# A change to a kernel

A Trainium2 kernel in raw Bass for eight cores. Each change is traced through the code before it is run; then its result is given, and at the end why.

## The inputs

From the reference program:

~~~python
kernel_name = 'mk_seq_postln_d1_jaxref_1024_0dbc5d'
def setup_inputs(seed: int = 0):
    np.random.seed(seed)
    _w = jnp.asarray
    def _L0_attn_setup():
        import jax, jax.numpy as jnp
        import numpy as np
        B, L, D, H = (4, 4096, 1024, 16)
        HD = D // H
        SCALE = 1.0 / np.sqrt(HD)
        key = jax.random.key(seed)
        ks = jax.random.split(key, 6)
        x = jax.random.normal(ks[0], (B, L, D), dtype=jnp.float32)
        Wqkv_w = jax.random.normal(ks[1], (3 * D, D), dtype=jnp.float32) * (1.0 / np.sqrt(D))
        Wqkv_b = jax.random.normal(ks[2], (3 * D,), dtype=jnp.float32) * 0.02
        out_w = jax.random.normal(ks[3], (D, D), dtype=jnp.float32) * (1.0 / np.sqrt(D))
        out_b = jax.random.normal(ks[4], (D,), dtype=jnp.float32) * 0.02
        gamma_raw = jax.random.uniform(ks[5], (H,), dtype=jnp.float32, minval=0.0, maxval=2.0)
        return {'x': x, 'Wqkv_w': Wqkv_w, 'Wqkv_b': Wqkv_b, 'out_w': out_w, 'out_b': out_b, 'gamma_raw': gamma_raw}
    _L0_attn_in = _L0_attn_setup()
    def _L0_ffn_setup():
        import jax, jax.numpy as jnp
        import numpy as np
        D_IN, D_HID = (1024, 4096)
        def _ternary(key, shape):
            return jax.random.randint(key, shape, -1, 2).astype(jnp.float32)
        def _tlin(x, w, s):
            return jnp.einsum('bsi,oi->bso', x, w) * s
        key = jax.random.key(seed)
        ks = jax.random.split(key, 12)
        inv = lambda fan: 1.0 / np.sqrt(fan).astype(np.float32)
        return {'x': jax.random.normal(ks[0], (4, 2048, D_IN), dtype=jnp.float32), 'w1_w': _ternary(ks[1], (D_HID, D_IN)), 'w1_s': jax.random.uniform(ks[2], (D_HID,), dtype=jnp.float32) * inv(D_IN), 'w2_w': _ternary(ks[3], (D_HID, D_IN)), 'w2_s': jax.random.uniform(ks[4], (D_HID,), dtype=jnp.float32) * inv(D_IN), 'h1_w': _ternary(ks[5], (D_HID, D_HID)), 'h1_s': jax.random.uniform(ks[6], (D_HID,), dtype=jnp.float32) * inv(D_HID), 'h2_w': _ternary(ks[7], (D_HID, D_HID)), 'h2_s': jax.random.uniform(ks[8], (D_HID,), dtype=jnp.float32) * inv(D_HID), 'w3_w': _ternary(ks[9], (D_IN, D_HID)), 'w3_s': jax.random.uniform(ks[10], (D_IN,), dtype=jnp.float32) * inv(D_HID)}
    _L0_ffn_in = _L0_ffn_setup()
    _d = {
        "L0_attn_x": _L0_attn_in["x"],
        "L0_attn_Wqkv_w": _L0_attn_in["Wqkv_w"],
        "L0_attn_Wqkv_b": _L0_attn_in["Wqkv_b"],
        "L0_attn_out_w": _L0_attn_in["out_w"],
        "L0_attn_out_b": _L0_attn_in["out_b"],
        "L0_attn_gamma_raw": _L0_attn_in["gamma_raw"],
        "L0_ffn_w1_w": _L0_ffn_in["w1_w"],
        "L0_ffn_w1_s": _L0_ffn_in["w1_s"],
        "L0_ffn_w2_w": _L0_ffn_in["w2_w"],
        "L0_ffn_w2_s": _L0_ffn_in["w2_s"],
        "L0_ffn_h1_w": _L0_ffn_in["h1_w"],
        "L0_ffn_h1_s": _L0_ffn_in["h1_s"],
        "L0_ffn_h2_w": _L0_ffn_in["h2_w"],
        "L0_ffn_h2_s": _L0_ffn_in["h2_s"],
        "L0_ffn_w3_w": _L0_ffn_in["w3_w"],
        "L0_ffn_w3_s": _L0_ffn_in["w3_s"],
    }
    _x0 = _d["L0_attn_x"]
    _d["L0_attn_x"] = jax.random.normal(jax.random.fold_in(jax.random.key(seed), 1), (8, 2048, 1024), dtype=_x0.dtype)
    del _x0
    return _d
~~~

## The kernel

This version passes the check below. Parts that the changes do not touch are left out, as marked.

~~~python
import numpy as np
from contextlib import ExitStack
import concourse.bass as bass
import concourse.mybir as mybir
from concourse.bass_utils import run_bass_kernel_spmd
F32 = mybir.dt.float32
BF16 = mybir.dt.bfloat16
AF = mybir.ActivationFunctionType
ALU = mybir.AluOpType
D = 1024
T = 2048
H = 16
TW = 512
NW = T // TW
NCORE = 8
NCH = T // 128
CF = {}
_o = 0
for _n, _w in (("qkb", 16), ("outb", 8), ("s1", 32), ("s2", 32), ("s1h", 32), ("s2h", 32), ("s3", 8),
               ("gam", 16), ("l0125", 1), ("eps", 1), ("emat", 128), ("tri", 128), ("t1m", 128), ("cvr", 64)):
    CF[_n] = (_o, _w)
    _o += _w
NCF = _o
LEAD = (0, 1, 1, 0)
FILLS = [[(2, 1, 2, 1)] * 4,
         [(2, 2, 2, 2), (2, 2, 2, 2), (3, 2, 2, 2), (2, 2, 2, 2)],
         [(2, 2, 2, 2), (2, 2, 2, 2), (3, 2, 2, 2), (2, 2, 2, 2)],
         [(2, 2, 2, 2), (2, 2, 2, 2), (3, 2, 2, 2), (3, 2, 2, 2)]]
PRE = 24
PRE_BANK = (3, 4, 7, 0, 1, 2, 5, 6)
def q_tiles(w):
    return [("qk", w, ot) for ot in range(8)]
def k_tiles(w):
    return [("qk", w, ot) for ot in range(8, 16)]
def v_tiles(w):
    return [("v", w, i) for i in (range(8) if w == 0 else (0, 2, 4, 6, 1, 3, 5, 7))]
WFROM = (6, 1)
def u_tiles(tb):
    return [("u", tb, ot, th, wi) for i in range(WFROM[tb]) for ot in (i, i + 16) for th in range(2) for wi in range(2)]
def pair_no(tb, i):
    return i - WFROM[0] if tb == 0 else 16 - WFROM[0] + i - WFROM[1]
WORDER = (1, 7, 6, 4, 5, 2, 3)
def made(tb, i, product, w):
    return 14 * pair_no(tb, i) + 2 * WORDER.index(product) + w + 1
B22, B11, T1, T4, T3, T7, T6 = range(7)
GROUPS = [("h1", m) for m in range(16)] + [("h2", m) for m in range(16)] + [("w3", m) for m in range(4)]
NG = len(GROUPS)
PLACE = {("h1", 0): (0, 1, 2, 3, 4, 5, 6), ("h2", 0): (7, 8, 2, 3, 4, 0, 1), ("w3", 0): (5, 6, 2, 3, 4, 7, 8),
         ("h1", 1): (2, 3, 4, 5, 6, 7, 8), ("h2", 1): (0, 1, 4, 5, 6, 2, 3), ("w3", 1): (7, 8, 4, 5, 6, 0, 1)}
ROWS_AT = {0: 0, 1: 2}
PLAIN = (0, 16, 32)
NEXT = {"h1": "h2", "h2": "w3"}
def prod(tb, g, k=0):
    return tb * (NG * 7 + len(PLAIN)) + g * 7 + sum(x < g for x in PLAIN) + k
def seven(tb, g):
    return tb * (NG - len(PLAIN)) + g - sum(x < g for x in PLAIN)
PAIR_A = {0: ((2, 7), (3, 8), (1, 9)), 1: ((8, 7), (9, 2), (1, 3))}
ROUND = (0, 4, 5, 6)
def unit_of(tb, g, role):
    if role in ("A11", "A12", "A21"):
        if g == 0 and role == "A21":
            return 10
        return PAIR_A[tb][("A11", "A12", "A21").index(role)][g % 2]
    if g == 0 and role == "A22":
        return 11
    return ROUND[(g + ("A22", "S5", "S2", "S1").index(role)) % 4]
def tile_order():
    tiles = v_tiles(0) + q_tiles(0) + k_tiles(0)
    first = []
    u0 = u_tiles(0)
    for w in range(NW):
        first.append(len(tiles))
        op = [("op", w - 1, oc) for oc in range(8)]
        stat = [("lm", w - 1), ("lq", w - 1)]
        if w == 0:
            tiles += v_tiles(1) + q_tiles(1) + k_tiles(1)
        elif w + 1 < NW:
            q = q_tiles(w + 1)
            v = v_tiles(w + 1)
            tiles += q[:1] + op + q[1:] + v[:2] + stat + v[2:] + k_tiles(w + 1)
        else:
            tiles += op + u0[:8] + stat + u0[8:24]
    after = len(tiles)
    u0 = u0[24:]
    tiles += u0[:4] + [("op", 3, oc) for oc in range(8)] + u0[4:16] + [("lm", 3), ("lq", 3)] + u0[16:]
    ends = [len(tiles)]
    u1 = u_tiles(1)
    tiles += u1[:8] + [("lm", 4), ("lq", 4), ("lm", 5), ("lq", 5)] + u1[8:]
    ends.append(len(tiles))
    tiles += [("lm", 6), ("lq", 6), ("lm", 7), ("lq", 7)]
    return tiles, first, after, ends
def panel_of(tile):
    tb, ot = tile[1:3]
    return tb * 32 + 2 * (ot % 16) + ot // 16
def build():
    nc = bass.Bass("TRN2", target_bir_lowering=False)
    def din(name, shape, dtype=F32):
        return nc.dram_tensor(name, list(shape), dtype, kind="ExternalInput").ap()
    xT = din("xT", (D, T))
    wT = din("wT", (D, 3 * D))
    vb = din("vb", (128, D))
    outT = din("outT", (D, D))
    w12 = din("w12", (32, 128, 2048))
    h1p = din("h1p", (32, 128, 4096))
    h2p = din("h2p", (32, 128, 4096))
    w3p = din("w3p", (8, 128, 4096))
    cfp = din("cfp", (128, NCF))
    cbp = din("cbp", (128, 256), BF16)
    yT = nc.dram_tensor("yT", [D, T], F32, kind="ExternalOutput").ap()
    x1d = nc.dram_tensor("x1d", [128, 16384], BF16, kind="Internal").ap()
    spd = nc.dram_tensor("spd", [4, 128, 15, 1024], BF16, kind="Internal").ap()
    TILES, STEP0, AFTER, ENDS = tile_order()
    NT = len(TILES)
    AT = {t: d for d, t in enumerate(TILES)}
    RING = (6, 7, 0, 1, 2, 3, 4, 5)
    def bank_of(d):
        if d < PRE:
            return PRE_BANK[d % 8]
        if d < AFTER:
            return d % 3
        if d < ENDS[0]:
            return RING[(d - ENDS[0]) % 8]
        if d < ENDS[1]:
            return RING[(d - ENDS[0]) % 8]
        return RING[d - ENDS[1]]
    BANK = [bank_of(d) for d in range(NT)]
    USE = []
    seen = [0] * 8
    UEND = []
    for d, b in enumerate(BANK):
        if d in ENDS:
            UEND.append(list(seen))
        USE.append(seen[b])
        seen[b] += 1
    PFIRST, PLAST = {}, {}
    for d, tl in enumerate(TILES):
        if tl[0] == "u":
            PFIRST.setdefault(panel_of(tl), d)
            PLAST[panel_of(tl)] = d
    PAIRS = [d for d in range(NT) if TILES[d][0] == "u" and TILES[d][4] == 1]
    PAIRNO = {d: j for j, d in enumerate(PAIRS)}
    with ExitStack() as ctx:
        e = ctx.enter_context
        R = e(nc.sbuf_tensor("R", [128, 65536], BF16))
        X1T = e(nc.sbuf_tensor("X1T", [128, 16384], BF16))
        PB = e(nc.sbuf_tensor("PB", [128, 16384], BF16))
        MB = e(nc.sbuf_tensor("MB", [128, 512], F32))
        VR = e(nc.sbuf_tensor("VR", [128, 512], F32))
        RS = e(nc.sbuf_tensor("RS", [128, 512], F32))
        TP = e(nc.sbuf_tensor("TP", [128, 1024], BF16))
        TMPA = e(nc.sbuf_tensor("TMPA", [128, 1024], F32))
        CFS = e(nc.sbuf_tensor("CFS", [128, NCF], F32))
        CBS = e(nc.sbuf_tensor("CBS", [128, 256], BF16))
        GROW = e(nc.sbuf_tensor("GROW", [128, 16], F32))
        LOGG = e(nc.sbuf_tensor("LOGG", [128, 16], F32))
        GCC = e(nc.sbuf_tensor("GCC", [128, 16], F32))
        PS = [e(nc.psum_tensor(f"PS{i}", [128, 512], F32)) for i in range(8)]
        def sem(name):
            return e(nc.semaphore(name))
        d_cf, d_cb, d_vb, d_xr, d_out = sem("d_cf"), sem("d_cb"), sem("d_vb"), sem("d_xr"), sem("d_out")
        d_ow, d_vw = [sem("d_ow0"), sem("d_ow1")], [sem("d_vw0"), sem("d_vw1")]
        d_xv = [sem(f"d_xv{i}") for i in range(8)]
        d_q = [sem(f"d_q{i}") for i in range(4)]
        d_k = [sem(f"d_k{i}") for i in range(4)]
        d_x1 = [sem(f"d_x1{i}") for i in range(2)]
        d_x = [None, None, sem("d_x2"), sem("d_x3")]
        d_wt = [sem(f"d_wt{i}") for i in range(4)]
        d_a = {role: [sem(f"d_{role}{i}") for i in range(2)] for role in ("A11", "A12", "A21", "A22")}
        d_xs, d_xu, d_res = sem("d_xs"), sem("d_xu"), sem("d_res")
        d_sp = [sem("d_sp0"), sem("d_sp1")]
        d_rl = [sem("d_rl0"), sem("d_rl1")]
        p_pr, p_w = sem("p_pr"), sem("p_w")
        d_u = {role: [sem(f"d_u{role}{i}") for i in range(2)] for role in ("A11", "A12", "A21", "A22")}
        v_tt, v_sw, v_w, v_g, s_w, s_si = sem("v_tt"), sem("v_sw"), sem("v_w"), sem("v_g"), sem("s_w"), sem("s_si")
        v_s, v_c, v_t, v_r, v_ac, v_q = (
            sem("v_s"), sem("v_c"), sem("v_t"), sem("v_r"), sem("v_ac"), sem("v_q"))
        s_c, s_g, s_q = sem("s_c"), sem("s_g"), sem("s_q")
        p_dn, p_sc, p_tr, p_y, p_kv = sem("p_dn"), sem("p_sc"), sem("p_tr"), sem("p_y"), sem("p_kv")
        ev = [sem(f"ev{i}") for i in range(8)]
        v_tab, v_qt, v_m, v_kw, v_sg, v_st = (
            sem("v_tab"), sem("v_qt"), sem("v_m"), sem("v_kw"), sem("v_sg"), sem("v_st"))
        v_sq, v_mrs, v_ap, v_nrm = sem("v_sq"), sem("v_mrs"), sem("v_ap"), sem("v_nrm")
        s_gate, s_tab, s_y, s_sb, s_rb, s_ln, s_rs = (
            sem("s_gate"), sem("s_tab"), sem("s_y"), sem("s_sb"), sem("s_rb"), sem("s_ln"), sem("s_rs"))
        def cf(name, i=0, n=None):
            o, w = CF[name]
            return CFS[:, o + i: o + i + (w if n is None else n)]
        IDENT = CBS[:, 0:128]
        ONESM = CBS[:, 128:256]
        Ra = R[:]
        R0a, R1a = Ra[:, 0:32768], Ra[:, 32768:65536]
        R0f, R1f = R0a.bitcast(F32), R1a.bitcast(F32)
        KT = PS[7][:].bitcast(BF16)
        SC = (PS[3], PS[4])
        YB, KVB = PS[5], PS[6]
        def qw(w, c, t0=0, n=512):
            o = (w % 2) * 12288 + c * 512 + t0
            return R0a[:, o:o + n]
        def kw(w, c, t0=0, n=512):
            o = (w % 2) * 12288 + 4096 + c * 512 + t0
            return R0a[:, o:o + n]
        def vw(w, tt, i0, n):
            o = (w % 2) * 12288 + 8192 + tt * 1024 + i0
            return R0a[:, o:o + n]
        def qtil(c, i0=0, n=1024):
            o = 24576 + (c % 2) * 1024 + i0
            return R0a[:, o:o + n]
        KTW = R0a[:, 26624:27648]
        def amat(g, i0=0, n=1024):
            o = 27648 + g * 1024 + i0
            return R0a[:, o:o + n]
        def sbt(c):
            o = 29696 + (c % 2) * 512
            return R0a[:, o:o + 512]
        SF = R0f[:, 15360:15872]
        GC = R0f[:, 15872:16384]
        def yw(w, c=0, n=512):
            o = (w % 2) * 4096 + c * 512
            return R1a[:, o:o + n]
        def r1(oc, n=512):
            return R1f[:, 4096 + oc * 512: 4096 + oc * 512 + n]
        def w2(c, o, n):
            return R1a[:, 16384 + c * 1024 + o: 16384 + c * 1024 + o + n]
        def qkwt(ot, c):
            o = (ot // 8) * 8192 + c * 1024 + (ot % 8) * 128
            return PB[:, o:o + 128]
        MSK = R1f[:, 12288:14336]
        DQ = R1f[:, 14336:15360]
        WUP = R1f[:, 15360:16384]
        def xs(slot, c, n=512):
            o = slot * 4096 + c * 512
            return X1T[:, o:o + n]
        Rf = Ra.bitcast(F32)
        ONESF = CFS[:, CF["tri"][0]:CF["tri"][0] + 128]
        def place(p, i0, n):
            if p < 7:
                return Ra[:, 0:57344].rearrange("p (i q) -> p i q", q=3584)[:, i0:i0 + n, p * 512:p * 512 + 512]
            return X1T[:, (p - 7) * 8192:(p - 6) * 8192].rearrange("p (i q) -> p i q", q=512)[:, i0:i0 + n, :]
        def opnd(kind, tb, o, i):
            p = PLACE[kind, tb][o]
            a = i * 3584 + p * 512
            return Ra[:, a:a + 512] if p < 7 else X1T[:, (p - 7) * 8192 + i * 512:(p - 7) * 8192 + i * 512 + 512]
        def unit(u, o=0, n=2048):
            if u < 8:
                return PB[:, u * 2048 + o:u * 2048 + o + n]
            return Ra[:, 57344 + (u - 8) * 2048 + o:57344 + (u - 8) * 2048 + o + n]
        def unit_f(u, j):
            a = 28672 + (u - 8) * 1024 + j * 512
            return Rf[:, a:a + 512]
        XU = (2, 3, 1, 0)
        def x1(tb, th, c):
            if tb == 0:
                return xs(th, c)
            q = th * 8 + c
            return unit(XU[q // 4], (q % 4) * 512, 512)
        def r2(n, oc):
            a = ((n % 2) * 8 + oc) * 1792 + ROWS_AT[(n - 4) // 2] * 256
            return Rf[:, a:a + 512]
        def ln_row(n, oc, m=512):
            return r1(oc, m) if n < 4 else r2(n, oc)
        def ln_b(n, oc, m=512):
            return xs(n, oc, m)
        def ln_q(n, oc, m=512):
            return yw(n, oc, m)
        def mean_of(n):
            return MB[:] if n < 4 else (unit_f(8, 0), unit_f(9, 1))[n % 2]
        def var_of(n):
            return VR[:] if n < 4 else (unit_f(8, 1), unit_f(10, 0))[n % 2]
        def rstd_of(n):
            return RS[:] if n < 4 else (unit_f(9, 0), unit_f(10, 1))[n % 2]
        ACC = (VR[:], RS[:])
        ACCQ = (unit_f(11, 0), unit_f(11, 1))
        SQ = TP[:].bitcast(F32)
        PBf = PB[:].bitcast(F32)
        SQS = (SQ, PBf[:, 1024:1536], PBf[:, 1536:2048], SQ)
        LAST_ROWS = ((6, 7), (6, 3), (7, 3), (7, 7))
        EB, CB, MC = TMPA[:, 0:512], TMPA[:, 512:1024], MB[:]
        rows = Ra[:, 0:57344].rearrange("p (i q) -> p i q", q=3584)
        WBASE = (PLACE["h1", 0][T1], PLACE["h1", 1][T1])
        def ublock(tb, i, role):
            u = 4 + (2 * i + (role[1] == "2")) % 4
            return unit(u).rearrange("p (w h k) -> p w h k", w=2, h=2)[:, :, int(role[2]) - 1, :]
        def wsum(tb, i, k):
            if k == 3:
                return ublock(tb, i, "A21")
            r = {1: 2 * (i % 2), 2: 4, 4: 6}[k]
            return rows[:, r:r + 2, (WBASE[tb] + 2) * 512:(WBASE[tb] + 3) * 512]
        def tsum(tb, j):
            if tb == 0:
                return unit((0, 1, 8, 9)[j - 1]).rearrange("p (c t) -> p c t", c=4)
            if j < 4:
                return rows[:, 10:14, (WBASE[1] + j - 1) * 512:(WBASE[1] + j) * 512]
            return rows[:, 14:16, WBASE[1] * 512:WBASE[1] * 512 + 1024]
        def tchunk(tb, j, c):
            if tb == 1 and j == 4:
                return tsum(tb, 4)[:, c // 2, (c % 2) * 512:(c % 2) * 512 + 512]
            return tsum(tb, j)[:, c, :]
        def xblock(tb, name):
            th, kh = int(name[2]) - 1, int(name[1]) - 1
            return xs(th, 4 * kh, 2048) if tb == 0 else unit(XU[2 * th + kh])
        def fbuf(tb, j):
            if j >= 10:
                return (TMPA[:, 0:512], TMPA[:, 512:1024], SQ)[j - 10]
            return Rf[:, j * 1792 + WBASE[tb] * 256:j * 1792 + WBASE[tb] * 256 + 512]
        M1, M7, U2 = (0, 1), (2, 3), (4, 5)
        CW = {("21", 0): 6, ("22", 0): 7, ("11", 0): 8, ("12", 0): 9, ("21", 1): 10, ("22", 1): 11, ("11", 1): 12}
        def wbanks(i, w):
            return PS[((4, 5), (0, 1))[(15 - i) % 2][w]][:], PS[(2, 6)[w]][:], PS[(3, 7)[w]][:]
        def wload(tb, i):
            n = sum(j % 2 == i % 2 for j in range(WFROM[tb], i + 1))
            return n if tb == 0 else n + sum(j % 2 == i % 2 for j in range(WFROM[0], 16))
        def wt_count(k):
            return k // 4 + 1 if k < 32 else WFROM[0] // 2 + (k - 32) // 4 + 1
        def staged(g):
            return TP[:] if g == 0 else unit(10 + g % 2, 0, 1024)
        def banks(G):
            return [PS[3 * (G % 2) + i][:] for i in range(3)]
        def gh(tb, g):
            return tb * 32 + g
        def ln_src(n, oc):
            return AT[("op", n, oc)]
        def tmpa(j):
            return TMPA[:, (j % 2) * 512:(j % 2) * 512 + 512]
        def evac(d):
            return ev[BANK[d]], USE[d] + 1
        yTr = yT.rearrange("(c p) t -> p c t", p=128)
        xTr = xT.rearrange("(c p) t -> p c t", p=128)
        wTr = wT.rearrange("(c p) o -> p c o", p=128)
        x1r = x1d.rearrange("p (w c t) -> p w c t", w=4, c=8)
        outTr = outT.rearrange("(c p) o -> p c o", p=128)
        block = e(nc.Block())
        @block.sync
        def _(q):
            q.dma_start(out=CFS[:], in_=cfp).then_inc(d_cf, 16)
            q.dma_start(out=CBS[:], in_=cbp).then_inc(d_cb, 16)
            q.wait_ge(d_xv[3], 32)
            q.dma_start(out=TMPA[:], in_=vb).then_inc(d_vb, 16)
            q.wait_ge(p_dn, PRE)
            for w in range(NW):
                for oc in range(8):
                    if w > 0:
                        q.wait_ge(v_nrm, 8 * (w - 1) + oc + 1)
                    q.dma_start(out=r1(oc), in_=xTr[:, oc, w * TW:(w + 1) * TW]).then_inc(d_xr, 16)
            for w in range(NW):
                q.wait_ge(v_nrm, 8 * (w + 1))
                q.dma_start(out=x1d[:, w * 4096:(w + 1) * 4096], in_=X1T[:, w * 4096:(w + 1) * 4096]).then_inc(d_xs, 16)
            def store_rows(n):
                for oc in range(8):
                    q.wait_ge(v_nrm, 8 * n + oc + 1)
                    q.dma_start(out=yTr[:, oc, (n - 4) * TW:(n - 3) * TW], in_=ln_row(n, oc)).then_inc(d_out, 16)
            q.wait_ge(d_xs, 64)
            for tb in range(2):
                for li, kind in enumerate(("h1", "h2")):
                    k = 2 * tb + li
                    for m in range(15):
                        q.wait_ge(s_g, 4 * gh(tb, 16 * li + m) + 2)
                        q.dma_start(out=spd[k, :, m, :], in_=staged(16 * li + m)).then_inc(d_sp[m % 2], 16)
                    q.wait_ge(d_sp[0], 16 * 8 * (k + 1))
                    q.wait_ge(d_sp[1], 16 * 7 * (k + 1))
                    for j, o in enumerate((T7, T6)):
                        q.wait_ge(p_pr, prod(tb, 16 * li + 15, j + 1))
                        q.dma_start(out=place(PLACE[NEXT[kind], tb][o], 0, 15),
                                    in_=spd[k, :, :, j * 512:(j + 1) * 512]).then_inc(d_rl[j], 16)
                for m in range(4):
                    if m > 0:
                        q.wait_ge(v_r, 16 * tb + 4 * m)
                    q.dma_start(out=unit(10).rearrange("p (w c t) -> p w c t", w=2, c=2),
                                in_=x1r[:, 2 * tb:2 * tb + 2, m::4, :]).then_inc(d_res, 16)
                if tb == 0:
                    for i, u in enumerate(XU):
                        q.wait_ge(p_pr, prod(0, 35, 1 if i == 3 else 0))
                        q.dma_start(out=unit(u), in_=x1d[:, 8192 + i * 2048:8192 + (i + 1) * 2048]).then_inc(d_xu, 16)
                store_rows(4 + 2 * tb)
                store_rows(5 + 2 * tb)
            q.wait_ge(d_out, 16 * 32)
        @block.gpsimd
        def _(g):
            def load_x(w):
                g.dma_start(out=X1T[:, w * 4096:(w + 1) * 4096].rearrange("p (c t) -> p c t", c=8),
                            in_=xTr[:, :, w * TW:(w + 1) * TW]).then_inc(d_x[w], 16)
            def load_w2(src, half, done):
                slot = R1a[:, 16384:24576].rearrange("p (c o) -> p c o", c=8)
                g.dma_start(out=slot[:, :, half * 512:half * 512 + 512], in_=src[:, :, half * 512:half * 512 + 512]
                            ).then_inc(done[half], 16)
            def panel(n):
                tb, j = n // 32, n % 32
                if j >= 4:
                    g.wait_ge(p_dn, PLAST[n - 4] + 1)
                elif tb == 0:
                    g.wait_ge(p_dn, AT[("qk", 3, 15)] + 1)
                else:
                    g.wait_ge(p_pr, prod(0, 35, 2 + j))
                    g.wait_ge(v_s, 5 * seven(1, 0))
                g.dma_start(out=unit(4 + n % 4), in_=w12[j // 2 + 16 * (j % 2)]).then_inc(d_wt[n % 4], 16)
            def pair_blocks(tb, i):
                for role, last in (("A21", 7), ("A11", 6), ("A22", 4), ("A12", 3)):
                    if i < 2:
                        g.wait_ge(p_pr, prod(0, 35, 4 + (role[1] == "2")))
                        g.wait_ge(v_s, 5 * seven(1, 0))
                    elif i - 2 < WFROM[tb]:
                        g.wait_ge(p_dn, PLAST[tb * 32 + 2 * (i - 2) + (role[1] == "2")] + 1)
                    else:
                        g.wait_ge(p_w, made(tb, i - 2, last, 1))
                    src = w12[i + (16 if role[1] == "2" else 0)].rearrange("p (w h k) -> p w h k", w=2, h=2)
                    g.dma_start(out=ublock(tb, i, role), in_=src[:, :, int(role[2]) - 1, :]).then_inc(d_u[role][i % 2], 16)
            def block_of(kind, m, role):
                src, step = {"h1": (h1p, 16), "h2": (h2p, 16), "w3": (w3p, 4)}[kind]
                return src[m + (step if role[1] == "2" else 0)][:, 0:2048] if role[2] == "1" else \
                    src[m + (step if role[1] == "2" else 0)][:, 2048:4096]
            def load_block(tb, i, role):
                kind, m = GROUPS[i]
                g.dma_start(out=unit(unit_of(tb, i, role)), in_=block_of(kind, m, role)).then_inc(d_a[role][i % 2], 16)
            wv = wTr[:, :, 2048:3072]
            for c in range(8):
                g.dma_start(out=xs(0, c), in_=xTr[:, c, 0:TW]).then_inc(d_xv[c], 16)
                g.dma_start(out=w2(c, 0, 1024), in_=wv[:, c, :]).then_inc(d_xv[c], 16)
            for i, done in ((0, d_q), (1, d_k)):
                for j in range(4):
                    o = i * 8192 + j * 2048
                    g.dma_start(out=PB[:, o:o + 2048].rearrange("p (c o) -> p c o", c=2),
                                in_=wTr[:, 2 * j:2 * j + 2, i * 1024:(i + 1) * 1024]).then_inc(done[j], 16)
            for j in range(2):
                g.dma_start(out=X1T[:, 4096 + j * 2048:4096 + (j + 1) * 2048].rearrange("p (c t) -> p c t", c=4),
                            in_=xTr[:, 4 * j:4 * j + 4, TW:2 * TW]).then_inc(d_x1[j], 16)
            load_x(2)
            for half in range(2):
                g.wait_ge(p_dn, AT[("v", 1, 6 + half)] + 1)
                load_w2(outTr, half, d_ow)
            load_x(3)
            for w in (2, 3):
                for half in range(2):
                    g.wait_ge(p_dn, AT[("op", w - 2, 3 + 4 * half)] + 1)
                    load_w2(wv, half, d_vw)
                for half in range(2):
                    g.wait_ge(p_dn, AT[("v", w, 6 + half)] + 1)
                    load_w2(outTr, half, d_ow)
            for tb in range(2):
                for i in range(16):
                    if i == 12:
                        if tb == 0:
                            g.wait_ge(v_m, 2 * NCH)
                            g.wait_ge(v_qt, NCH)
                            g.wait_ge(v_kw, NCH)
                        else:
                            g.wait_ge(v_nrm, 48)
                    if i < WFROM[tb]:
                        panel(tb * 32 + 2 * i)
                        panel(tb * 32 + 2 * i + 1)
                    else:
                        pair_blocks(tb, i)
                        if i >= 12:
                            load_block(tb, 0, ("A11", "A12", "A21", "A22")[i - 12])
                g.wait_ge(p_w, made(tb, 15, 3, 1))
                for role in ("A11", "A12", "A21"):
                    load_block(tb, 1, role)
                for i in range(1, NG):
                    if i > 1:
                        g.wait_ge(p_pr, prod(tb, i - 1))
                        for role in ("A11", "A12", "A21"):
                            load_block(tb, i, role)
                    g.wait_ge(p_pr, prod(tb, i - 1, 1))
                    load_block(tb, i, "A22")
        @block.tensor
        def _(t):
            def dense(d):
                tl = TILES[d]
                kind = tl[0]
                if kind == "u" and PFIRST[panel_of(tl)] == d:
                    k = panel_of(tl)
                    t.wait_ge(d_wt[k % 4], 16 * wt_count(k))
                if ENDS[0] <= d < ENDS[0] + 8 and BANK[d] < 6:
                    t.wait_ge(v_r, 12 if BANK[d] < 3 else 16)
                if d >= ENDS[1] and BANK[d] < 6:
                    t.wait_ge(v_r, 16 + 12)
                if USE[d] > 0:
                    t.wait_ge(ev[BANK[d]], USE[d])
                bank = PS[BANK[d]][:]
                if kind == "qk":
                    w, ot = tl[1], tl[2]
                    if ot == 0 and w >= 2:
                        t.wait_ge(d_x[w], 16)
                    for c in range(8):
                        mm = t.matmul(bank, qkwt(ot, c), xs(w, c), start=(c == 0), stop=(c == 7))
                elif kind == "v":
                    w, tt, ih = tl[1], tl[2] // 2, tl[2] % 2
                    if tl[2] < 2 and w >= 2:
                        t.wait_ge(d_vw[tl[2]], 16 * (w - 1))
                    for c in range(8):
                        if tl[2] == 0 and w == 1 and c % 4 == 0:
                            t.wait_ge(d_x1[c // 4], 16)
                        mm = t.matmul(bank, xs(w, c)[:, tt * 128:tt * 128 + 128], w2(c, ih * 512, 512),
                                      start=(c == 0), stop=(c == 7))
                elif kind == "op":
                    w, oc = tl[1], tl[2]
                    if oc == 0:
                        t.wait_ge(s_y, 8 * (w + 1))
                    if oc % 4 == 0 and w < 3:
                        t.wait_ge(d_ow[oc // 4], 16 * (w + 1))
                    for c in range(8):
                        mm = t.matmul(bank, w2(c, oc * 128, 128), yw(w, c), start=(c == 0), stop=(c == 7))
                elif kind in ("lm", "lq") and tl[1] >= 4:
                    n = tl[1]
                    t.wait_ge(v_ac if kind == "lm" else v_q, 26 if n == 6 else 14 * ((n - 4) // 2) + 13 + n % 2)
                    mm = t.matmul(bank, ONESF, (ACC if kind == "lm" else ACCQ)[n % 2], start=True, stop=True)
                elif kind in ("lm", "lq"):
                    n = tl[1]
                    t.wait_ge(s_rb, 8 * n + 8)
                    for c in range(8):
                        mm = t.matmul(bank, ONESM, ln_b(n, c) if kind == "lm" else ln_q(n, c),
                                      start=(c == 0), stop=(c == 7))
                else:
                    tb, ot, th, wi = tl[1:]
                    if tb == 0 and ot == 0 and th == 0 and wi == 0:
# ... lines 514 to 521 left out
            def scores(c, g):
                w, cl = c // 4, c % 4
                if 2 * c + g > 0:
                    t.wait_ge(v_m, 2 * c + g)
                for i in range(4):
                    for p0 in (0, 64):
                        mm = t.matmul(SC[p0 // 64][:, i * 128:i * 128 + 128],
                                      kw(w, 4 * g + i, cl * 128, 128)[p0:p0 + 64, :],
                                      qw(w, 4 * g + i, cl * 128, 128)[p0:p0 + 64, :],
                                      start=True, stop=True, tile_position=(p0, 0))
                mm.then_inc(p_sc, 1)
            def ktrans(c):
                if c == 0:
                    t.wait_ge(d_cb, 16)
                    for i in range(4, 8):
                        t.wait_ge(*evac(AT[("qk", 0, 8 + i)]))
                else:
                    t.wait_ge(v_kw, c)
                for pr in range(8):
                    mm = t.transpose(KT[:, pr * 128:pr * 128 + 128], kw(c // 4, pr, (c % 4) * 128, 128), IDENT)
                mm.then_inc(p_tr, 1)
# ... lines 543 to 563 left out
            def kvout(c):
                w, cl = c // 4, c % 4
                t.wait_ge(v_kw, c + 1)
                if c > 0:
                    t.wait_ge(v_st, c)
                for pr in range(8):
                    for p0 in (0, 64):
                        mm = t.matmul(KVB[p0:p0 + 64, pr * 64:pr * 64 + 64], KTW[:, pr * 128 + p0:pr * 128 + p0 + 64],
                                      vw(w, cl, pr * 128 + p0, 64), start=True, stop=True, tile_position=(0, p0))
                mm.then_inc(p_kv, 1)
# ... lines 574 to 593 left out
            def pair(tb, i):
                n = pair_no(tb, i)
                for k in WORDER:
                    for w in range(2):
                        L, B, X = wbanks(i, w)
                        bank = {1: L, 7: B, 6: L, 4: B, 5: L, 2: X, 3: L}[k]
                        if i == WFROM[tb] and k in (1, 7, 2) or i == WFROM[tb] + 1 and k == 1:
                            b = {1: ((4, 5), (0, 1))[(15 - i) % 2], 7: (2, 6), 2: (3, 7)}[k][w]
                            t.wait_ge(ev[b], UEND[tb][b])
# ... lines 603 to 629 left out
            def banks_free(tb, g):
                if g < 2:
                    n = pair_no(tb, 14 + g)
                    t.wait_ge(v_w, 6 * pair_no(tb, 15) + (2, 6)[g])
                    t.wait_ge(s_si, 4 * n + 4)
                    t.wait_ge(v_g, 4 * n + 4)
                elif GROUPS[g - 2][0] == "w3":
                    t.wait_ge(v_r, 16 * tb + 4 * (g - 33))
                else:
                    t.wait_ge(s_g, 4 * (gh(tb, g) - 1))
            def products(tb, g):
                kind, m = GROUPS[g]
                n = seven(tb, g)
                Y, W, X = banks(g)
# ... lines 644 to 667 left out
            def plain(tb, g):
                kind, m = GROUPS[g]
                hh = gh(tb, g)
                Y, W, X = banks(g)
                Z = PS[6][:]
# ... lines 673 to 692 left out
            def last_products():
# ... lines 694 to 696 left out
                Y, W, X = banks(g)
                banks_free(tb, g)
                for k, (bank, role, o) in enumerate(((Y, "S5", B22), (W, "S2", B11), (Y, "A22", T4), (X, "S1", T1),
# ... lines 700 to 711 left out
                    else:
                        dense(AT[("lm", 6)])
                        t.wait_ge(v_c, 5 * n + 4)
                        t.wait_ge(v_s, 5 * n + 5)
# ... lines 716 to 719 left out
                    mm.then_inc(p_pr, 1)
                for tile in (("lq", 6), ("lm", 7), ("lq", 7)):
                    dense(AT[tile])
            def group(tb, g):
                if g in PLAIN:
                    plain(tb, g)
                else:
                    products(tb, g)
# ... lines 728 to 762 left out
            for d in range(AFTER, ENDS[0]):
                dense(d)
            for i in range(WFROM[0], 16):
                pair(0, i)
            for g in range(NG):
                group(0, g)
            for d in range(ENDS[0], ENDS[1]):
                dense(d)
            for i in range(WFROM[1], 16):
                pair(1, i)
            for g in range(NG - 1):
# ... lines 774 to 776 left out
        def _(v):
            def dense_out(d):
# ... lines 779 to 792 left out
                elif kind == "op":
# ... lines 794 to 797 left out
                    v.scalar_tensor_tensor(r1(oc), bank, cf("outb", oc, 1), r1(oc), ALU.add, ALU.add
                                           ).then_inc(done, 1)
                elif kind == "lm":
                    n = tl[1]
                    v.wait_ge(p_dn, d + 1)
# ... lines 803 to 806 left out
                    v.tensor_mul(var_of(n), mean_of(n), mean_of(n)).then_inc(v_sq, 1)
                elif kind == "lq":
                    n = tl[1]
                    v.wait_ge(p_dn, d + 1)
# ... lines 811 to 820 left out
            def sum_s5(tb, g):
                v.wait_ge(d_a["A11"][g % 2], 16 * (18 * tb + g // 2 + 1))
                v.wait_ge(d_a["A12"][g % 2], 16 * (18 * tb + g // 2 + 1))
                if g > 0:
                    v.wait_ge(p_pr, prod(tb, g - 1, 2))
                v.tensor_tensor(unit(unit_of(tb, g, "S5")), unit(unit_of(tb, g, "A11")), unit(unit_of(tb, g, "A12")),
                                ALU.add).then_inc(v_s, 1)
            def sum_s2(tb, g):
                v.wait_ge(d_a["A21"][g % 2], 16 * (18 * tb + g // 2 + 1))
                v.wait_ge(d_a["A22"][g % 2], 16 * (18 * tb + g // 2 + 1))
                if g > 0:
                    v.wait_ge(p_pr, prod(tb, g - 1, 3))
                v.tensor_tensor(unit(unit_of(tb, g, "S2")), unit(unit_of(tb, g, "A21")), unit(unit_of(tb, g, "A22")),
                                ALU.add).then_inc(v_s, 1)
            def sum_s1(tb, g):
                if g > 0:
                    v.wait_ge(p_pr, prod(tb, g - 1, 6 if g - 1 in PLAIN else 4))
                v.tensor_tensor(unit(unit_of(tb, g, "S1")), unit(unit_of(tb, g, "A11")), unit(unit_of(tb, g, "A22")),
                                ALU.add).then_inc(v_s, 1)
            def differences(tb, g):
                a12, a21 = unit(unit_of(tb, g, "A12")), unit(unit_of(tb, g, "A21"))
                v.tensor_tensor(a12, unit(unit_of(tb, g, "A22")), a12, ALU.subtract).then_inc(v_s, 1)
                v.tensor_tensor(a21, unit(unit_of(tb, g, "A11")), a21, ALU.subtract).then_inc(v_s, 1)
            def sum_t1(tb, g):
                p = PLACE[GROUPS[g][0], tb]
                if g == 0:
                    v.wait_ge(v_g, 4 * pair_no(tb, 15) + 4)
                else:
                    v.wait_ge(s_g, 4 * gh(tb, g))
                v.tensor_tensor(place(p[T1], 0, 8), place(p[B11], 0, 8), place(p[B22], 0, 8), ALU.add)
                v.tensor_tensor(place(p[T1], 8, 8), place(p[B11], 8, 8), place(p[B22], 8, 8), ALU.add).then_inc(v_t, 1)
            def diff_t4(tb, g):
                p = PLACE[GROUPS[g][0], tb]
                if g > 0:
                    v.wait_ge(d_rl[0], 16 * (2 * tb + g // 16))
                v.tensor_tensor(place(p[T4], 0, 8), place(p[B11], 0, 8), place(p[T7], 0, 8), ALU.subtract)
                v.tensor_tensor(place(p[T4], 8, 8), place(p[B11], 8, 8), place(p[T7], 8, 8), ALU.subtract
                                ).then_inc(v_t, 1)
            def diff_t3(tb, g):
                p = PLACE[GROUPS[g][0], tb]
                if g > 0:
                    v.wait_ge(d_rl[1], 16 * (2 * tb + g // 16))
                v.tensor_tensor(place(p[T3], 0, 8), place(p[B22], 0, 8), place(p[T6], 0, 8), ALU.subtract)
                v.tensor_tensor(place(p[T3], 8, 8), place(p[B22], 8, 8), place(p[T6], 8, 8), ALU.subtract
                                ).then_inc(v_t, 1)
            def sum_t7(tb, g):
                p = PLACE[GROUPS[g][0], tb]
                v.wait_ge(p_pr, prod(tb, g, 6))
                v.wait_ge(v_t, 15 * tb + 5 * (g // 16) + 2)
                v.tensor_tensor(place(p[T7], 0, 8), place(p[T7], 0, 8), place(p[B22], 0, 8), ALU.add)
                v.tensor_tensor(place(p[T7], 8, 8), place(p[T7], 8, 8), place(p[B22], 8, 8), ALU.add).then_inc(v_t, 1)
            def sum_t6(tb, g):
                p = PLACE[GROUPS[g][0], tb]
                v.wait_ge(p_pr, prod(tb, g, 8))
                v.wait_ge(v_t, 15 * tb + 5 * (g // 16) + 3)
                v.tensor_tensor(place(p[T6], 0, 8), place(p[B11], 0, 8), place(p[T6], 0, 8), ALU.add)
                v.tensor_tensor(place(p[T6], 8, 8), place(p[B11], 8, 8), place(p[T6], 8, 8), ALU.add).then_inc(v_t, 1)
            def row_of(tb, m, k):
                return ((4 + 2 * tb, m + 4), (5 + 2 * tb, m), (4 + 2 * tb, m), (5 + 2 * tb, m + 4))[k]
# ... lines 880 to 894 left out
            def squares(tb, m, k):
                n, oc = row_of(tb, m, k)
                if m == 0 and k < 2:
                    return
                done = 14 * tb + (4 * m + k - 2)
                v.wait_ge(s_q, 16 * tb + 4 * m + k + 1)
                if done - 14 * tb >= 2:
                    v.wait_ge(v_q, done - 1)
                v.tensor_tensor(ACCQ[n % 2], ACCQ[n % 2], SQ, ALU.add).then_inc(v_q, 1)
            def plain_out(tb, g):
                kind, m = GROUPS[g]
                Y, W, X = banks(g)
# ... lines 907 to 925 left out
            def combos(tb, g):
                kind, m = GROUPS[g]
                n = seven(tb, g)
                Y, W, X = banks(g)
# ... lines 930 to 973 left out
            def group_out(tb, g):
                if g in PLAIN:
                    plain_out(tb, g)
                else:
                    combos(tb, g)
            def last_row(j, row, src, first):
                n, oc = row
                o = ((n % 2) * 2 + (oc >= 4)) * 512
                if j == 0:
                    v.wait_ge(d_res, 16 * 8)
                v.scalar_tensor_tensor(r2(n, oc), src, cf("s3", oc, 1), unit(10, o, 512), ALU.mult, ALU.add
                                       ).then_inc(v_r, 1)
                v.wait_ge(v_r, 16 + 12 + j + 1)
                v.wait_ge(v_ac, 14 + first)
                v.tensor_tensor(ACC[n % 2], ACC[n % 2], r2(n, oc), ALU.add).then_inc(v_ac, 1)
            def last_square(j, n, first):
                v.wait_ge(s_q, 16 + 12 + j + 1)
                v.wait_ge(v_q, 14 + first)
                v.tensor_tensor(ACCQ[n % 2], ACCQ[n % 2], SQS[j], ALU.add).then_inc(v_q, 1)
            def centre(n, a, b):
                v.wait_ge(*evac(AT[("lm", n)]))
                v.wait_ge(s_q, 32 if n == 7 else 30)
                for oc in range(a, b):
                    v.tensor_sub(ln_row(n, oc), ln_row(n, oc), mean_of(n)).then_inc(v_ap, 1)
            def scale_rows(n):
                v.wait_ge(s_rs, n + 1)
                for oc in range(8):
                    v.wait_ge(v_ap, 8 * n + oc + 1)
                    v.tensor_mul(ln_row(n, oc), ln_row(n, oc), rstd_of(n)).then_inc(v_nrm, 1)
            def last_out():
# ... lines 1004 to 1006 left out
                Y, W, X = banks(g)
# ... lines 1008 to 1027 left out
                last_row(2, LAST_ROWS[2], EB, 10)
                dense_out(AT[("lm", 6)])
                last_square(2, 7, 10)
                centre(6, 0, 3)
                v.wait_ge(p_pr, prod(tb, g, 7))
                v.tensor_tensor(W, MC, W, ALU.subtract).then_inc(v_c, 1)
                dense_out(AT[("lq", 6)])
                v.wait_ge(v_c, k7 + 5)
                last_row(3, LAST_ROWS[3], W, 13)
                centre(6, 3, 8)
                last_square(3, 7, 13)
                dense_out(AT[("lm", 7)])
                dense_out(AT[("lq", 7)])
                scale_rows(6)
                centre(7, 0, 8)
                scale_rows(7)
            def mean_rstd(n):
                v.wait_ge(s_rs, n + 1)
                v.tensor_mul(mean_of(n), mean_of(n), rstd_of(n)).then_inc(v_mrs, 1)
            def apply(n, a, b):
                for oc in range(a, b):
                    v.tensor_mul(ln_row(n, oc), ln_row(n, oc), rstd_of(n)).then_inc(v_ap, 1)
                v.wait_ge(v_mrs, n + 1)
                for oc in range(a, b):
                    v.wait_ge(v_ap, 8 * n + oc + 1)
                    v.tensor_sub(xs(n, oc) if n < 4 else ln_row(n, oc), ln_row(n, oc), mean_of(n)).then_inc(v_nrm, 1)
            def qscale(c):
                w, cl = c // 4, c % 4
                if cl == 0 and w == 0:
                    v.wait_ge(s_tab, 2)
                if cl == 0:
                    for ot in (1, 3, 5, 7) if w == 0 else (5, 6, 7):
                        v.wait_ge(*evac(AT[("qk", w, ot)]))
                if c >= 2:
                    v.wait_ge(p_y, 2 * c - 2)
                src = R0a[:, (w % 2) * 12288:(w % 2) * 12288 + 4096].rearrange("p (c t) -> p c t", c=8)
                v.tensor_tensor(qtil(c).rearrange("p (c t) -> p c t", c=8), src[:, :, cl * 128:cl * 128 + 128],
                                DQ.rearrange("p (c t) -> p c t", c=8), ALU.mult).then_inc(v_qt, 1)
            def mask(c, g):
                v.wait_ge(p_sc, 2 * c + g + 1)
                v.tensor_tensor(amat(g, 0, 512), SC[0][:], MSK[:, g * 1024:g * 1024 + 512], ALU.mult)
                v.tensor_tensor(amat(g, 512, 512), SC[1][:], MSK[:, g * 1024 + 512:g * 1024 + 1024], ALU.mult
                                ).then_inc(v_m, 1)
            def kscale(c):
                v.wait_ge(p_tr, c + 1)
                if c > 0:
                    v.wait_ge(p_kv, c)
                v.tensor_tensor(KTW[:, 0:512], KT[:, 0:512], WUP[:, 0:512], ALU.mult)
                v.tensor_tensor(KTW[:, 512:1024], KT[:, 512:1024], WUP[:, 512:1024], ALU.mult).then_inc(v_kw, 1)
            def state_decay(c):
                if c > 0:
                    v.wait_ge(v_st, c)
                v.wait_ge(s_sb, c + 1)
                v.tensor_mul(SF, SF, GC).then_inc(v_sg, 1)
            def state_add(c):
                v.wait_ge(p_kv, c + 1)
                v.wait_ge(v_sg, c + 1)
                v.tensor_tensor(SF, SF, KVB[:], ALU.add).then_inc(v_st, 1)
# ... lines 1086 to 1159 left out
            def weight_sums(tb, i):
                n = pair_no(tb, i)
                for role in ("A21", "A22", "A11"):
                    v.wait_ge(d_u[role][i % 2], 16 * wload(tb, i))
                if i >= WFROM[tb] + 2:
                    v.wait_ge(p_w, made(tb, i - 2, 5, 1))
                a11, a21 = ublock(tb, i, "A11"), ublock(tb, i, "A21")
                v.tensor_tensor(wsum(tb, i, 1), a21, ublock(tb, i, "A22"), ALU.add).then_inc(v_sw, 1)
                v.wait_ge(v_sw, 4 * n + 1)
                v.tensor_tensor(a21, a11, a21, ALU.subtract).then_inc(v_sw, 1)
                if i > WFROM[tb]:
                    v.wait_ge(p_w, made(tb, i - 1, 6, 1))
                v.tensor_tensor(wsum(tb, i, 2), wsum(tb, i, 1), a11, ALU.subtract).then_inc(v_sw, 1)
            def weight_sum_4(tb, i):
                n = pair_no(tb, i)
                v.wait_ge(d_u["A12"][i % 2], 16 * wload(tb, i))
                v.wait_ge(v_sw, 4 * n + 3)
                if i > WFROM[tb]:
                    v.wait_ge(p_w, made(tb, i - 1, 3, 1))
                v.tensor_tensor(wsum(tb, i, 4), ublock(tb, i, "A12"), wsum(tb, i, 2), ALU.subtract).then_inc(v_sw, 1)
            def combine(tb, i, c, w):
                n = pair_no(tb, i)
                L, B, X = wbanks(i, w)
                product, copy, at, bank = {"21": (4, U2, 5, B), "22": (5, M7, 3, L), "11": (2, M1, 1, X)}[c]
                v.wait_ge(p_w, made(tb, i, product, w))
                v.wait_ge(s_w, 6 * n + at + w)
                if n > 0:
                    v.wait_ge(v_g, 4 * (n - 1) + 3)
                v.tensor_tensor(fbuf(tb, CW[c, w]), bank, fbuf(tb, copy[w]), ALU.add).then_inc(v_w, 1)
# ... lines 1189 to 1202 left out
            def pair_out(tb, i, todo):
                if i > WFROM[tb]:
                    u_out(tb, i - 1, "12")
                weight_sum_4(tb, i)
# ... lines 1207 to 1223 left out
            def u_stage(tb, first, last, todo):
                stat = AT[("lq", 3 if tb == 0 else 5)]
                for d in range(first, last):
                    tl = TILES[d]
                    if tl == ("u", tb, WFROM[tb] + 15, 0, 1):
                        weight_sums(tb, WFROM[tb])
                    dense_out(d)
                    if d == first + 3:
                        x1_sums(tb)
                    if tl[0] == "u" and tl[4] == 1 and d >= stat + 4:
# ... lines 1234 to 1237 left out
                        todo = todo[2:]
                for i in range(WFROM[tb], 16):
                    pair_out(tb, i, todo[:tb + 1])
                    todo = todo[tb + 1:]
# ... lines 1242 to 1249 left out
        def _(s):
# ... lines 1251 to 1274 left out
            def stat_src(n, k):
                s.wait_ge(*evac(ln_src(n, 2 * k)))
                s.wait_ge(*evac(ln_src(n, 2 * k + 1)))
                s.copy(ln_b(n, 2 * k, 1024), ln_row(n, 2 * k, 1024)).then_inc(s_rb, 1)
                s.wait_ge(p_dn, AT[("op", n, 7)] + 1)
                s.activation(ln_q(n, 2 * k, 1024), ln_row(n, 2 * k, 1024), AF.Square).then_inc(s_rb, 1)
            def rstd(n):
                s.wait_ge(*evac(AT[("lq", n)]))
                s.activation(var_of(n), var_of(n), AF.Ln, bias=cf("eps")).then_inc(s_ln, 1)
                s.wait_ge(s_ln, n + 1)
                s.activation(rstd_of(n), var_of(n), AF.Exp, scale=-0.5).then_inc(s_rs, 1)
            def square_row(tb, m, k):
                n, oc = ((4 + 2 * tb, m + 4), (5 + 2 * tb, m), (4 + 2 * tb, m), (5 + 2 * tb, m + 4))[k]
                s.wait_ge(v_r, 16 * tb + 4 * m + k + 1)
                if m == 0 and k < 2:
                    dst = ACCQ[n % 2]
                else:
                    dst = SQ
                    done = 14 * tb + 4 * m + k - 2
                    if done > 0:
                        s.wait_ge(v_q, done)
                s.activation(dst, r2(n, oc), AF.Square).then_inc(s_q, 1)
# ... lines 1297 to 1319 left out
            def group_copies(tb, g):
# ... lines 1321 to 1323 left out
                Y, W, X = banks(g)
# ... lines 1325 to 1340 left out
            def last_out():
# ... lines 1342 to 1344 left out
                Y, W, X = banks(g)
# ... lines 1346 to 1359 left out
            def group_out(tb, g):
                kind, m = GROUPS[g]
                Y, W, X = banks(g)
# ... lines 1363 to 1373 left out
            def y_store(c, g):
                w, cl = c // 4, c % 4
                s.wait_ge(p_y, 2 * c + g + 1)
                dst = yw(w, 4 * g, 2048).rearrange("p (c t) -> p c t", c=4)[:, :, cl * 128:cl * 128 + 128]
                s.copy(dst, YB[:].rearrange("p (c t) -> p c t", c=4)).then_inc(s_y, 1)
            def state_cast(c):
                s.wait_ge(v_st, c + 1)
                s.copy(sbt(c + 1), SF).then_inc(s_sb, 1)
            def pair_out(tb, i):
                n = pair_no(tb, i)
                for k, (product, buf) in enumerate(((1, M1), (7, M7), (6, U2))):
                    for w in range(2):
                        L, B, X = wbanks(i, w)
# ... lines 1387 to 1450 left out
            for d in range(AFTER, ENDS[0]):
                dense_out(d)
                tl = TILES[d]
                if tl == ("op", 3, 7):
                    todo = 0
                elif tl[0] == "lq":
                    rstd(3)
                elif todo < 4 and tl[0] == "u" and tl[4] == 0:
                    stat_src(3, todo)
                    todo += 1
            for i in range(WFROM[0], 16):
                pair_out(0, i)
            for g in range(NG):
                group_out(0, g)
            for d in range(ENDS[0], ENDS[1]):
                dense_out(d)
                if TILES[d] == ("lq", 5):
                    rstd(4)
                    rstd(5)
            for i in range(WFROM[1], 16):
                pair_out(1, i)
            for g in range(NG - 1):
# ... lines 1473 to 1475 left out
def _panels(w):
    O, I = w.shape
    no, ni = O // 128, I // 128
    return np.ascontiguousarray(w.reshape(no, 128, ni, 128).transpose(0, 3, 2, 1)).reshape(no, 128, I)
def _colvec(v):
    return np.ascontiguousarray(v.reshape(-1, 128).T)
# ... lines 1482 to 1522 left out
~~~

## The check

Each version is built for the chip and then run in the instruction-level simulator with its race detector on. The run must end, and the outputs must be finite and agree with the reference within bounds. A version can fail by a data race, a semaphore race, a deadlock, NaN or inf, wrong values, a read of memory that it has not written, or a refusal by the build. The simulator fills memory that was never written with NaN and refuses most reads of bytes that still belong to an earlier tile. The race detector takes semaphore waits and drains, with what follows from them, as order. Queue order serves between TensorE's matmuls and transposes, except in the row-tile case below; on another engine it does not order a compute instruction's write after an earlier compute instruction's read, whatever the distance. It also counts as data races, when nothing orders them, two engines on one PSUM bank and 32-partition quadrant, reads included; two matmuls from different row tiles of one tiling mode into one bank and quadrant; and two Pool instructions in which different Q7 cores both read or both write the same 16 partitions, the cores being counted from each operand's start partition. A wait on an engine's compute instruction covers its earlier compute instructions. Most reads of SBUF or PSUM bytes last written under another tensor's name are refused, padding included.

## Change 1, to the kernel above

~~~diff
--- before.py
+++ after.py
@@ -34,7 +34,7 @@
     return [("qk", w, ot) for ot in range(8, 16)]
 def v_tiles(w):
     return [("v", w, i) for i in (range(8) if w == 0 else (0, 2, 4, 6, 1, 3, 5, 7))]
-WFROM = (6, 1)
+WFROM = (5, 1)
 def u_tiles(tb):
     return [("u", tb, ot, th, wi) for i in range(WFROM[tb]) for ot in (i, i + 16) for th in range(2) for wi in range(2)]
 def pair_no(tb, i):
@@ -82,7 +82,7 @@
             tiles += op + u0[:8] + stat + u0[8:24]
     after = len(tiles)
     u0 = u0[24:]
-    tiles += u0[:4] + [("op", 3, oc) for oc in range(8)] + u0[4:16] + [("lm", 3), ("lq", 3)] + u0[16:]
+    tiles += u0[:4] + [("op", 3, oc) for oc in range(8)] + u0[4:12] + [("lm", 3), ("lq", 3)] + u0[12:]
     ends = [len(tiles)]
     u1 = u_tiles(1)
     tiles += u1[:8] + [("lm", 4), ("lq", 4), ("lm", 5), ("lq", 5)] + u1[8:]
@@ -310,7 +310,7 @@
             n = sum(j % 2 == i % 2 for j in range(WFROM[tb], i + 1))
             return n if tb == 0 else n + sum(j % 2 == i % 2 for j in range(WFROM[0], 16))
         def wt_count(k):
-            return k // 4 + 1 if k < 32 else WFROM[0] // 2 + (k - 32) // 4 + 1
+            return k // 4 + 1 if k < 32 else sum(j % 4 == k % 4 for j in range(2 * WFROM[0])) + (k - 32) // 4 + 1
         def staged(g):
             return TP[:] if g == 0 else unit(10 + g % 2, 0, 1024)
         def banks(G):
~~~

### Trace

1. The hunks, in order.
 - `WFROM = (5, 1)`: block 0 has 40 direct u tiles (was 48) and pairs 5..15 (11, was 10). It feeds `pair_no`, `made`, `wload`, `pair_blocks`, `weight_sums`, panels, `UEND` and `PAIRS`.
 - `tile_order`: `u0[4:12]`, then `lm 3`/`lq 3`, then `u0[12:]`. It moves the bank ring and the ACT/DVE work keyed to tiles.
 - `wt_count`: the `d_wt` offset for panels 32 and up.

2. Tile list. After `u0 = u0[24:]`, 16 tiles remain. The stretch AFTER..ENDS[0] is 4+8+8+2+4 = 26 long, formerly 34. Both are 2 mod 8, so `RING[(d - ENDS[0]) % 8]` starts at RING[6] as before. The last eight banks are 6,7 (`u0[10:12]`), 0 (`lm`), 1 (`lq`) and 2,3,4,5 (`u0[12:16]`). Every sub-run is even, so wi=0/wi=1 tiles stay adjacent.

3. Does ACT still make the statistics inputs before `lm 3`? `stat_src(3, todo)` runs at wi=0 u tiles after op(3,7): `u0[4]`, 6, 8, 10, exactly four. Two increments each bring `s_rb` from 24 to 32, and PE waits `8 * n + 8` = 32. The last of them follows tile `u0[10]`, which PE issues before `lm`, so no cycle forms.

4. Panel counts. Block 0 loads panels 0..9. For k=8 and 9 the wait is 16*3 (loads 0,4,8 or 1,5,9). For k=32 and 33 the residues 0 and 1 were met three times, so the new formula gives 3+0+1 = 4, the true load number. The old `WFROM[0] // 2` would give 3; the hunk corrects that.

5. Block slots. Pair 5 roles use unit 4+(10 or 11)%4 = 6 and 7. The loads wait on `PLAST[6]` and `PLAST[7]`, whose panels sit in units 6 and 7. Pair 6 uses units 4 and 5 after PLAST[8], PLAST[9]. Pair 7 uses `made(0, 5, ...)`. `wload(0,5)`=1, `wload(0,6)`=1, `wload(0,15)`=6. In block 1, `wload(1,1)` = 1+6 = 7: six odd pairs precede it. Even pair 2 gives 1+5 = 6. All match.

6. Could the earlier `weight_sums(0,5)` deadlock or overwrite live data? It fires at tile ("u",0,20,0,1), index 37, or `u0[13]`. Its DMA needs PLAST[7], index 31 (`u0[7]`), already done. It writes rows 2,3 place 4 (9216..9728, 12800..13312) and rows 4,5 (16384.., 19968..). These were V of window 2 and Q/K of window 3. Tile op(3,0) waits `s_y` 32, hence y of chunk 15; TensorE keeps its matmuls in order, and DVE passes later `p_dn` waits. DVE's own Q reads are expected to reach PE through `v_qt` (the waiting line of `yout` is left out).

7. Banks. `wbanks(5)` has L=(4,5), since (15-5)%2=0, and pair 6 has (0,1). The guards compute the same banks: i==WFROM for 1, 7, 2; i==WFROM+1 for 1. They wait `UEND[0][b]`, which now includes the evacuations of `lm`/`lq` in banks 0 and 1. Pair 15 still ends on (4,5), so `banks_free` keeps its layout; its counts use `pair_no(0,15)`=10, giving `v_w` 62 and 66. Block 1 numbers start at 11.

8. Layer-norm rows. Only `u0[15]` satisfies wi=1 and d >= stat+4, where three tiles did before. The called lines 1234-1237 are left out; `todo = todo[2:]` shows two entries. If `todo` is eight rows, oc 2..7 go to pairs 5..10. Do the pairs overwrite `r1`? `r1(oc)` occupies 40960+oc*1024, inside rows 11..13. Pair 11 may write place 5 over r1(1), read in the u stage. Row 12 covers r1(2)..part of r1(5), done by pair 8; row 13 starts within r1(5) and r1(6), done by pair 9. Scratch `fbuf` stops below 34304.

9. Step 8 needs more than queue order for DVE write after read. Each `weight_sums` has `v.wait_ge(v_sw, 4 * n + 1)` on a compute instruction's increment after the earlier applies, and such a wait covers earlier compute instructions of that engine. That closes the overlap, for r1(6) as well.

10. Later users. Window 3 reaches `v_nrm` 32 at about pair 10. The sync store waits for that count, and its following `d_xs` 64 precedes group work. RS stays live until then; the ACC use of VR and RS begins in w3 groups. The pass over X1T place 8 depends on left-out gelu waits, unaltered in text.

11. PAIRNO for block 1 starts at 20, still even, so `tmpa` keeps its parity. No operand changes engine or shape.

12. The riskiest access is pair 11..13 output over `r1` while normalization now lags; the `v_sw` wait closes it under the eight-entry reading. Counts follow WFROM throughout the printed lines. A pass is forecast, with the left-out `todo` handling the main doubt.

Verdict before the run: it passes the check (chance of passing: 77 in 100).

### Result

The version passed the check. It also gave the right result on a Trainium2 chip.

## Why change 1 passed

A near version failed with a data race:

~~~text
RaceCondition: Single-core race (core 0)
READ(PB) without proper synchronization with prior op WRITE(PB) that updates d_wt0 to 64, but this READ only waited on d_wt0 >= 48. The prior op is SDMA packets on SWDGE queue 0 (qPoolDynamic) engines 0,1,2,3,4,5,6,7,8,9,10,11,12,13,14,15 (#236 on engine 0).
Prior Instruction I-724 :  PL DMACopy out=[dt.bfloat16@PB_set+8192:[[16384, 128], [1, 2048]]] in=[dt.float32@w12_set:[[2048, 128], [1, 2048]]] queue=qPoolDynamic mode=Copy oob_is_err=True cce_op=AluOpType.bypass single_packet=False ant_dge_precooked=False  update:S[d_wt0]+=16
[cut]
~~~

From that version to this one:

~~~diff
--- before.py
+++ after.py
@@ -311,5 +311,5 @@
             return n if tb == 0 else n + sum(j % 2 == i % 2 for j in range(WFROM[0], 16))
         def wt_count(k):
-            return k // 4 + 1 if k < 32 else WFROM[0] // 2 + (k - 32) // 4 + 1
+            return k // 4 + 1 if k < 32 else sum(j % 4 == k % 4 for j in range(2 * WFROM[0])) + (k - 32) // 4 + 1
         def staged(g):
             return TP[:] if g == 0 else unit(10 + g % 2, 0, 1024)
~~~

The easiest break is the weight-panel count across the two blocks. `panel` adds 16 to `d_wt[n % 4]` for every panel loaded. With `WFROM = (5, 1)`, block 0 loads panels 0 to 9, so `d_wt0` (panels 0, 4, 8) and `d_wt1` (1, 5, 9) reach 48, while the other two reach 32. Panels 32 and 33 are fourth loads and need 64.

The new `wt_count` counts three earlier loads for each and gives 3 + 0 + 1 = 4. The old term `WFROM[0] // 2` gives 2 + 0 + 1 = 3, a wait of 48 that panels 8 and 9 already met. In the former kernel, 6 // 2 = 3 was right for both residues.

The near version's message shows this: the write brings `d_wt0` to 64, the read waited for 48, and `PB_set+8192` is `unit(4)`, loaded from `w12[0]`, hence panel 32. The cut message does not print the reading instruction; it is likely the first block 1 `u` matmul.

The deciding rule comes from the message and from the Trainium skill's DMA page: once that DMA's full increment has arrived, the data has landed; a wait that earlier loads already met does not show it. The near version on a chip: not run.

The trace in hindsight. The forecast was right. Step 4 decided it: it gave 4 loads for panels 32 and 33 and named the old value 3, exactly the near version's fault.

Step 8 is incomplete in "row 13 starts within r1(5) and r1(6), done by pair 9": row 13 spans 46592 to 50176 and also holds r1(7), 48128 to 49152, which under the eight-entry reading is done by pair 10. That still precedes pair 13, so the conclusion stands.

Steps 6, 8, 9, 10 and 12 rested partly on left-out lines: `yout`, the `todo` list, the placing of `weight_sums` and the output writes. The pass settles those doubts for this version under the simulator, and the chip run gave the right result.

To carry over. When a change alters how many panels an earlier stage loads on rotating DMA semaphores, recount the loads per semaphore by residue. A closed form such as `WFROM[0] // 2` may hold only for the old count.
